# A change to a kernel

A Trainium2 kernel in raw Bass. Each change is traced through the code before it is run; then its result is given, and at the end why.

## The inputs

From the reference program:

~~~python
kernel_name = 'mk_seq_preln_d1_jaxref_r4_22fa54'
~~~

The reference program's inputs, by name, type and shape:

~~~text
L0_attn_hidden_states: float32 [8, 512, 256]
L0_attn_Wq: float32 [256, 256]
L0_attn_Wk: float32 [256, 256]
L0_attn_Wv: float32 [256, 256]
L0_attn_Wo: float32 [256, 256]
L0_attn_rel_emb: float32 [32, 16]
L0_ffn_gate_w: float32 [7, 256]
L0_ffn_expert_bias: float32 [7]
L0_ffn_sw1: float32 [256, 256]
L0_ffn_sb1: float32 [256]
L0_ffn_sw2: float32 [256, 256]
L0_ffn_sb2: float32 [256]
L0_ffn_rw1: float32 [7, 256, 256]
L0_ffn_rb1: float32 [7, 256]
L0_ffn_rw2: float32 [7, 256, 256]
L0_ffn_rb2: float32 [7, 256]
~~~

## The kernel

This version passes the check below. Parts that the changes do not touch are left out, as marked.

~~~python
from contextlib import ExitStack
import concourse.bass as bass
from concourse import mybir
F32 = mybir.dt.float32
F32R = mybir.dt.float32r
BF16 = mybir.dt.bfloat16
U32 = mybir.dt.uint32
ALU = mybir.AluOpType
ACT = mybir.ActivationFunctionType
P = 128
B, S, D = 8, 512, 256
H, DH = 16, 16
TT = S // P
MC = D // P
HG, HPG = 4, 4
# ... lines 16 to 18 left out
NB = 32
FAR = 91
NE = 8
NR = 7
# ... lines 23 to 25 left out
VLEN = 1024
TW = 896
BW = 2 * (FAR - 1) + P
KQ = 64
# ... lines 30 to 35 stand in the diff
def band_start(kt):
    return S - 1 - (FAR - 1) - (P - 1) - P * kt
def band(kt):
    return max(0, band_start(kt)), min(S, band_start(kt) + BW)
DW = B // 2 * H * S // P
def den_rows(t, stride, width, late, lead=0):
    return bass.AP(t.tensor, lead + late * (B // 2 * H * stride), [[stride, B // 2 * H], [width, S // width], [1, width]])
def raw(t):
    return t.bitcast(F32)
def wait_apart(engine, passed, sem, value):
    engine.wait_ge(sem, value)
    if not isinstance(value, int):
        engine.sem_inc(passed, 1)
def split_weights(dve, src, hi, lo, done, count):
    dve.tensor_copy(hi, src).then_inc(done, 1)
    dve.wait_ge(done, count + 1)
    dve.tensor_tensor(lo, src, hi, ALU.subtract).then_inc(done, 1)
    return count + 2
def layer_kernel(nc, x, wqT, wkT, wvT, woT, rel_emb, gateT, expert_bias, w1, b1, w2, b2,
                 by_distance, far_table, key_rows, out):
    x_t = x.rearrange("b (t p) d -> b p t d", p=P)
# ... lines 57 to 59 left out
    q_dram = dram("q_parts", (B, HG, HPG, DH, 2, S), F32)
    k_dram = dram("k_parts", (B, HG, HPG, DH, 2, S), F32)
    v_dram = dram("v_rows", (B, HG, P, TT * HPG * DH), F32)
    ctx_dram = dram("ctx", (B, HG, P, S), F32)
    bias_dram = dram("bias_by_distance", (H, VLEN), F32)
    bias_parts_dram = dram("bias_parts_by_distance", (2, H, VLEN), F32)
    rden_dram = dram("inverse_denominators", (B, H, S), F32)
    far_dram = dram("bias_far", (H, KF, S), F32)
    top = ExitStack()
    with top:
        def mk(ctx):
            return (lambda n, s, d: ctx.enter_context(nc.sbuf_tensor(n, s, d)),
                    lambda n, s, d: ctx.enter_context(nc.psum_tensor(n, s, d)),
                    lambda n: ctx.enter_context(nc.semaphore(n)))
        sb, _, sem = mk(top)
        ident = sb("ident", [P, P], F32)
# ... lines 76 to 142 stand in the diff
        nonlocal count
        ins.then_inc(chain, 1)
        count = count + 1
        wait_apart(pool, passed, chain, count)
# ... lines 147 to 150 left out
    link(pool.tensor_scalar(tmp[:, 1, :], tmp[:, 1, :], -0.5, 1.5, ALU.mult, ALU.add))
    return count, pool.tensor_tensor(rstd, rstd, tmp[:, 1, :], ALU.mult)
# ... lines 153 to 164 stand in the diff
        rtmp = sb("rtmp", [P, 2, TT], F32)
        rstd = sb("rstd", [P, 2, TT], F32)
        xh = sb("xh", [P, TT, D], F32)
        xT = sb("xT", [P, 2, 2, MC, S], F32R)
        qk = sb("qk", [P, 4, 2, S], F32R)
        vs = sb("vs", [P, HG, TT, HPG * DH], F32)
# ... lines 171 to 191 stand in the diff
                        sp.dma_start(xt[:, par], x_t[b + 2]).then_inc(x_loaded[par], 16)
                    for m in range(4):
                        wait_apart(sp, passed, qk_lo, 4 * b + m + 1)
                        dst = (q_dram, k_dram)[m // 2]
                        hg = 2 * (m % 2)
                        sp.dma_start(dst[b, hg:hg + 2].rearrange("g h d a s -> (g h d) a s"),
                                     raw(qk[:, m])).then_inc(qk_out[m], 16)
# ... lines 199 to 215 stand in the diff
                    _, last = rsqrt_steps(pool, passed, mv[:, par], half[:], rstd[:, par], rtmp, chain, 5 * b)
                    last.then_inc(rstd_done, 1)
                with pool.Fori(0, B // 2) as i:
                    for par in range(2):
# ... lines 220 to 229 stand in the diff
                        dve.wait_ge(var_done, 4 * b)
                    for t in range(TT):
                        dve.bn_stats(stats[:, t], xt[:, par, t]).then_inc(st_done, 1)
# ... lines 233 to 235 left out
                def normalise(b, par, first):
                    dve.wait_ge(rstd_done, b + 1)
                    if not first:
                        dve.wait_ge(xT_mm, 2 * b)
                    for t in range(TT):
                        ins = dve.tensor_scalar(xh[:, t], xt[:, par, t], mv[:, par, t, 0:1], rstd[:, par, t:t + 1],
                                                ALU.subtract, ALU.mult)
                        ins.then_inc(xh_done, 1)
                def normalised_lo(b, par):
                    for c in range(MC):
                        dve.wait_ge(hiT, 2 * b + c + 1)
                        dve.tensor_tensor(xT[:, par, 1, c], pT[:, c], xT[:, par, 0, c], ALU.subtract).then_inc(loT, 1)
                def slot(b, par, i, one, two):
                    for m in range(4):
                        if m == 2 and one:
                            normalise(b + 1, 1 - par, False)
                        dve.wait_ge(qk_hi, 4 * b + m + 1)
                        dve.scalar_tensor_tensor(out=qk[:, m, 1], in0=pQ[:, m % 2, ORDER[m // 2]], scalar=SCALE if m < 2 else 1.0,
                                                 in1=qk[:, m, 0], op0=ALU.mult, op1=ALU.subtract).then_inc(qk_lo, 1)
                    if one:
                        normalised_lo(b + 1, 1 - par)
# ... lines 257 to 266 stand in the diff
                slot(B - 1, 1, 3, False, False)
            @block.scalar
            def _(act):
                def normalised_hi(b, par):
                    for c in range(MC):
                        act.wait_ge(xT_mm, 2 * b + c + 1)
                        act.activation(xT[:, par, 0, c], pT[:, c], ACT.Copy).then_inc(hiT, 1)
                def slot(b, par, one, first=False):
                    for m in range(4):
                        act.wait_ge(qk_mm, 4 * b + m + 1)
                        if not first:
                            act.wait_ge(qk_out[m], 16 * b)
                        act.activation(qk[:, m, 0], pQ[:, m % 2, ORDER[m // 2]], ACT.Copy,
                                       scale=SCALE if m < 2 else 1.0).then_inc(qk_hi, 1)
                    if one:
                        normalised_hi(b + 1, 1 - par)
                    if not first:
                        act.wait_ge(v_out, 16 * b)
                    for t2 in range(2):
# ... lines 286 to 293 stand in the diff
                        slot(2 * i + par, par, True)
                slot(B - 2, 0, True)
                slot(B - 1, 1, False)
            @block.tensor
            def _(pe):
                def turn(b, par, first=False):
# ... lines 300 to 302 left out
                    for c in range(MC):
                        for t in range(TT):
                            ins = pe.transpose(pT[:, c, P * t:P * t + P], xh[:, t, P * c:P * c + P], ident[:])
                        ins.then_inc(xT_mm, 1)
                def slot(b, par, one, first=False):
                    pe.wait_ge(loT, 2 * b + 2)
                    for m in range(4):
# ... lines 310 to 312 left out
                        for k, (c, (a, z)) in enumerate((c, hl) for c in range(MC) for hl in HL):
                            ins = pe.matmul(pQ[:, m % 2], w_p[:, a, w, c, P * h:P * h + P], xT[:, par, z, c],
                                            start=k == 0, stop=k == 5)
                        ins.then_inc(qk_mm, 1)
                    if one:
                        turn(b + 1, 1 - par)
                    for t2 in range(2):
                        if not first:
                            pe.wait_ge(v_done, 2 * b + t2 - 1)
                        for u in range(2):
                            t = 2 * t2 + u
                            for k, (c, (a, z)) in enumerate((c, hl) for c in range(MC) for hl in HL):
# ... lines 325 to 332 stand in the diff
                    for par in range(2):
# ... lines 334 to 354 stand in the diff
        nmax = sb("nmax", [P, 2, TT, 2], F32)
        nparts = sb("nparts", [P, 2, TT, 2, KM], BF16)
# ... lines 357 to 375 stand in the diff
            "s_mm", "max_done", "split_done", "nchain", "m_turned", "m_copied"))
        e_mm, biased, exp_done, pv_done, ones_set, v_ready, evac = (sem(n) for n in (
# ... lines 378 to 380 left out
        PLACES = [*range(TURN1 + 1), "pair 1", *range(TURN1 + 1, TURN0 + 1), "pair 0", *range(TURN0 + 1, 16)]
        BANK = {what: k % 3 for k, what in enumerate(PLACES)}
# ... lines 383 to 430 stand in the diff
                    if not (first and u < 2):
                        wait_apart(sp, passed, evac, s - 1)
                        store_ctx(quad - (1 if u < 2 else 0), (u + 2) % 4, u % 2)
# ... lines 434 to 455 stand in the diff
                        for par in range(2):
                            wait_apart(sp, passed, c_out[par], 16 * (NI // 2 - 2))
                        sp.dma_start(den[:], den_rows(ctx_dram, 2 * DH * S, DW, 0, DH * S)).then_inc(den_ld, 16)
                    if u == 3:
                        wait_apart(sp, passed, den_inv, 1)
                        sp.dma_start(den_rows(rden_dram, S, DW, 0), den[:]).then_inc(rden_out, 16)
# ... lines 462 to 466 left out
                wait_apart(sp, passed, rden_out, 16)
            @block.gpsimd
            def _(pool):
# ... lines 470 to 473 left out
                def split(m, pair):
# ... lines 475 to 480 left out
                    pool.tensor_tensor(nrest[:, pair], nmax[:, pair], out[:, :, :, 0], ALU.subtract).then_inc(nchain, 1)
# ... lines 482 to 484 left out
                    pool.tensor_tensor(out[:, :, :, 2], nrest[:, pair], out[:, :, :, 1], ALU.subtract).then_inc(split_done, 1)
                with pool.Fori(0, QUADS) as i:
                    for u in range(4):
# ... lines 488 to 490 left out
                        wait_apart(pool, passed, v_ld[u], 16 * (i + 1))
                        wait_apart(pool, passed, pv_done, PV0 + 4 * m - 4)
                        pool.tensor_copy(v_aug[:, u % 2, :, :, 0:DH],
# ... lines 494 to 501 stand in the diff
                    if new and t == 0:
                        dve.wait_ge(near_ld[j], 16 * (quad + 1))
# ... lines 504 to 508 left out
                    lead = P * t
# ... lines 510 to 512 left out
                def add_band(n, u, quad, r):
# ... lines 514 to 518 left out
                    lead = a - band_start(t)
                    dve.tensor_tensor(pE[:, t, a:z], pE[:, t, a:z], bandV[:, j, lead:lead + z - a],
                                      ALU.add).then_inc(biased, 1)
                def slot(n, u, quad, last=False):
                    for r in range(16):
                        ahead, unit = divmod(16 + r + LEAD, 16)
                        if not (last and u + ahead > 3):
                            maxima(n + ahead, quad + (u + ahead) // 4, u + ahead == 4, unit)
                        if r in BY_VECTOR:
                            add_band(n, u, quad, r)
# ... lines 529 to 541 left out
            def _(act):
# ... lines 543 to 572 left out
                def copy_ctx(n, par, stores):
# ... lines 574 to 576 left out
                    act.activation(ctx_sb[:, par], pC[:, ORDER[0]], ACT.Copy).then_inc(evac, 1)
# ... lines 578 to 581 left out
                with act.Fori(1, QUADS - 1) as i:
                    for u in range(4):
                        slot(4 * i + u, u, i)
                for u in range(4):
                    slot(NI - 4 + u, u, QUADS - 1, last=True)
                copy_ctx(NI - 2, 0, NI // 2 - 1)
                copy_ctx(NI - 1, 1, NI // 2 - 1)
            @block.tensor
# ... lines 590 to 596 stand in the diff
                        pe.wait_ge(qk_ld[r], 16 * 9 * rounds)
                    await_bank(m, unit, HELD[unit])
                    pe.matmul(pS[:, BANK[unit]], q_st[0:KQ, r, j, P * t:P * t + P], k_st[0:KQ, r, j],
# ... lines 600 to 608 left out
                def turn_max(m, pair, scored):
# ... lines 610 to 612 left out
                    for t in range(TT):
                        ins = pe.matmul(pS[0:2 * KM, BANK[f"pair {pair}"], P * t:P * t + P],
# ... lines 615 to 634 left out
                def values(n, par, t, first=False):
# ... lines 636 to 640 left out
                    for j in range(HPG):
                        ins = pe.matmul(pC[32 * j:32 * j + 32], v_aug[:, par, t, j], prob[:, par, 4 * j + t],
                                        start=t == 0, stop=t == TT - 1, skip_group_check=True)
                    ins.then_inc(pv_done, 1)
                def slot(n, u, quad, first=False, last=False):
                    for r in range(16):
                        j, t = r // 4, r % 4
                        ahead, unit = divmod(16 + r + LEAD, 16)
                        if not (last and u + ahead > 3):
                            scores(n + ahead, (u + ahead) % 4, quad + 1 + (u + ahead) // 4, unit // 4, unit % 4)
                        exponents(n, u, j, t, quad, u, first and u == 0)
                        if r == TURN1 - LEAD:
                            turn_max(n, 1, None if last and u == 3 else n + 1)
                        if r == TURN0 - LEAD and not (last and u == 3):
                            turn_max(n + 1, 0, n + 1)
                        if t == 3 and not (first and u == 0):
                            values(n - 1, (u + 1) % 2, j, first and u == 1)
# ... lines 658 to 663 left out
                with pe.Fori(1, QUADS - 1) as i:
                    for u in range(4):
                        slot(4 * i + u, u, i)
                for u in range(4):
                    slot(NI - 4 + u, u, QUADS - 1, last=True)
                for t in range(TT):
                    values(NI - 1, 1, t)
# ... lines 671 to 690 stand in the diff
        cT = sb("cT", [P, 2, MC, S], F32R)
        stats = sb("stats2", [P, TT, 6], F32)
# ... lines 693 to 709 left out
        h_f = sb("h_f", [P, 2, 2, S], F32)
        h_p = sb("h_p", [P, 2, 2, 2, S], F32R)
# ... lines 712 to 723 stand in the diff
            for par in range(2):
                batch(par, par, 0, par == 0, False)
            with eng.Fori(1, B // 2 - 1) as i:
                for par in range(2):
                    batch(2 * i + par, par, i, False, False)
            for par in range(2):
                batch(B - 2 + par, par, B // 2 - 1, False, par == 1)
# ... lines 731 to 739 stand in the diff
                        sp.dma_start(cn[:, c], rows[0]).then_inc(s["cn_ld"], 16)
                        sp.dma_start(rb[:, c], bass.AP(rden_dram.tensor, b * (H * S) + c * (H // MC * S),
# ... lines 742 to 760 stand in the diff
                sp.dma_start(den_rows(rden_dram, S, DW, 1), den[:]).then_inc(s["rden_out"], 16)
                wait_apart(sp, passed, s["rden_out"], 16)
                def batch(b, par, i, first, last):
                    if not (isinstance(b, int) and b >= B - 2):
                        wait_apart(sp, passed, s["c_lo"], 2 * b + 4)
                        load(b + 2)
                    wait_apart(sp, passed, s["acc"], 32 * b + 32)
                    sp.dma_start(g["out_t"][b], x1[:, par]).then_inc(st[par], 16)
                    if not (isinstance(b, int) and b >= B - 2):
                        wait_apart(sp, passed, st[par], 16 * (i + 1))
                        sp.dma_start(x1[:, par], g["x_t"][b + 2]).then_inc(x_ld[par], 16)
# ... lines 772 to 775 left out
            def _(pool):
                pool.memset(half[:], -0.5).then_inc(s["half_set2"], 1)
                pool.memset(lgT[:], -BIG).then_inc(s["lg_set"], 1)
                for e in range(NE):
                    pool.memset(number[:, e:e + 1], float(e)).then_inc(s["numbered"], 1)
                wait_apart(pool, passed, s["half_set2"], 1)
                def inverse_deviation(b):
                    wait_apart(pool, passed, s["var2"], 4 * b + 4)
                    _, ins = rsqrt_steps(pool, passed, mv, half[:], rstd[:], rtmp, s["chain2"], 5 * b)
                    ins.then_inc(s["rstd2d"], 1)
                inverse_deviation(0)
                with pool.Fori(1, B) as b:
                    inverse_deviation(b)
            @block.vector
            def _(dve):
                def weights_lo(k):
                    dve.wait_ge(s["w_hi"], k + 1)
                    dve.tensor_tensor((w1p, w2p)[k % 2][:, k // 2, 1], wst[:, k % WS], (w1p, w2p)[k % 2][:, k // 2, 0],
                                      ALU.subtract).then_inc(s["w_lo"], 1)
                def context(b):
                    dve.wait_ge(s["cn_ld"], 16 * 2 * MC * (b + 1))
                    dve.tensor_tensor(cn[:], cn[:], rb[:], ALU.mult).then_inc(s["c_ready"], 1)
# ... lines 798 to 813 left out
                def normalise(b, par):
                    dve.wait_ge(s["rstd2d"], b + 1)
                    for t in range(TT):
                        dve.tensor_scalar(xh[:, t], x1[:, par, t], mv[:, t, 0:1], rstd[:, t:t + 1],
                                          ALU.subtract, ALU.mult).then_inc(s["xh2d"], 1)
# ... lines 819 to 878 left out
                def add(b, par, e, first):
                    n = NE * b + e
                    for t in range(TT):
                        if t % 2 == 0:
                            dve.wait_ge(s["d_mm"], 2 * n + t // 2 + 1)
                        row = x1[:, par, t]
                        if not (first and e == 0):
                            dve.wait_ge(s["acc"], 4 * n + t - 3)
                        dve.scalar_tensor_tensor(out=row, in0=pD[:, t // 2, t % 2], scalar=combine[:, par, t, e:e + 1],
                                                 in1=row, op0=ALU.mult, op1=ALU.add).then_inc(s["acc"], 1)
# ... lines 889 to 894 left out
                            mix(b + 1, 1 - par, i + par, e)
                for k in range(4):
# ... lines 897 to 903 stand in the diff
                dve.wait_ge(s["numbered"], NE)
                for stage in range(NE):
                    mix(0, 0, 0, stage)
                    for k in range(4 + 2 * stage, min(6 + 2 * stage, 2 * NE)):
                        weights_lo(k)
# ... lines 909 to 911 left out
            def _(act):
                def weights_hi(k):
                    act.wait_ge(wst_ld[k % WS], 16 * (k // WS + 1))
                    act.activation((w1p, w2p)[k % 2][:, k // 2, 0], wst[:, k % WS], ACT.Copy).then_inc(s["w_hi"], 1)
# ... lines 916 to 1037 left out
        far = 8 + (np.log(f / np.float32(8)) / np.float32(math.log(16)) * np.float32(8)).astype(np.int32)
# ... lines 1039 to 1046 left out
    near = hot(bucket(np.where(used, d, 0)), used)
    far_b, far_u = np.zeros((TT, S), np.int64), np.zeros((TT, S), bool)
    q = np.arange(S)
    for kt in range(TT):
# ... lines 1051 to 1053 left out
    rows = np.zeros((KM + KF, S), np.float32)
# ... lines 1055 to 1064 left out
    near, far, rows = bucket_tables()
# ... lines 1066 to 1085 left out
~~~

## The check

Each version is built for the chip and then run in the instruction-level simulator with its race detector on. The run must end, and the outputs must be finite and agree with the reference within bounds. A version can fail by a data race, a semaphore race, a deadlock, NaN or inf, wrong values, a read of memory that it has not written, or a refusal by the build. The simulator fills memory that was never written with NaN and refuses most reads of bytes that still belong to an earlier tile. The race detector takes semaphore waits and drains, with what follows from them, as order. Queue order serves between TensorE's matmuls and transposes, except in the row-tile case below; on another engine it does not order a compute instruction's write after an earlier compute instruction's read, whatever the distance. It also counts as data races, when nothing orders them, two engines on one PSUM bank and 32-partition quadrant, reads included; two matmuls from different row tiles of one tiling mode into one bank and quadrant; and two Pool instructions in which different Q7 cores both read or both write the same 16 partitions, the cores being counted from each operand's start partition. A wait on an engine's compute instruction covers its earlier compute instructions. Most reads of SBUF or PSUM bytes last written under another tensor's name are refused, padding included.

## Change 1, to the kernel above

~~~diff
--- before.py
+++ after.py
@@ -30,6 +30,8 @@
 KM = 3
 KF = 8
 KS = KQ + KM + KF
+RING = 4
+WS = 4
 BY_VECTOR = (2, 5, 6, 9, 13, 14)
 ORDER = (slice(None, None, -1), slice(None))
 HL = ((0, 0), (0, 1), (1, 0))
@@ -76,67 +78,65 @@
         ident_r = sb("ident_r", [P, P], F32R)
         ident_b = sb("ident_b", [P, P], BF16)
         passed = sem("passed")
-        prepare(nc, mk, locals())
-        project(nc, mk, locals())
-        attend(nc, mk, locals())
+        wst = sb("wst", [P, WS, MC, D], F32)
+        x1 = sb("x1", [P, 2, TT, D], F32)
+        wo_f = sb("wo_f", [P, MC, D], F32)
+        ga_f = sb("ga_f", [P, MC, NR], F32)
+        eb = sb("eb", [NR, 1], F32)
+        b1s = sb("b1s", [P, NE, 2], F32)
+        b2s = sb("b2s", [NE, D], F32)
+        wst_ld = [sem(f"wst_ld{k}") for k in range(WS)]
+        x_ld = [sem("x_ld0"), sem("x_ld1")]
+        small_ld = sem("small_ld")
+        with ExitStack() as ctx:
+            sb, _, sem = mk(ctx)
+            near = sb("near", [P, HPG, TW], F32)
+            bandT = sb("bandT", [P, HPG, 2, BW], F32R)
+            bandV = sb("bandV", [P, HPG, BW], F32)
+            q_st = sb("q_st", [P, RING, HPG, S], F32R)
+            k_st = sb("k_st", [P, RING, HPG, S], F32R)
+            v_raw = sb("v_raw", [P, RING, TT * HPG * DH], F32)
+            near_ld = [sem(f"near_loaded{j}") for j in range(HPG)]
+            band_ld = [sem(f"band_loaded{j}") for j in range(HPG)]
+            bandV_ld = [sem(f"bandV_loaded{j}") for j in range(HPG)]
+            qk_ld = [sem(f"qk_loaded{r}") for r in range(RING)]
+            v_ld = [sem(f"v_loaded{r}") for r in range(RING)]
+            rows_set = sem("rows_set")
+            loads = attention_loads(locals())
+            project(nc, mk, locals())
+            attend(nc, mk, locals())
         finish(nc, mk, locals())
-def prepare(nc, mk, g):
-    ident, ident_r, ident_b = g["ident"], g["ident_r"], g["ident_b"]
-    passed = g["passed"]
-    with ExitStack() as ctx:
-        sb, ps, sem = mk(ctx)
-        rel = sb("rel", [NB, H], F32)
-        hot = sb("hot", [NB, VLEN + TT * S], F32)
-        bias_sb = sb("bias_sb", [H, VLEN], F32)
-        parts_sb = sb("parts_sb", [H, 2, VLEN], F32R)
-        far_sb = sb("far_sb", [H, 2, TT * S], F32R)
-        acc = ps("acc_bias", [H, 6, 512], F32)
-        loaded, zeroed, id_done, mm, cp, st = (sem(n) for n in (
-            "loaded", "zeroed", "id_done", "bias_mm", "bias_copied", "bias_stored"))
-        with nc.Block() as block:
-            @block.sync
-            def _(sp):
-                sp.dma_start(rel[:], g["rel_emb"]).then_inc(loaded, 16)
-                sp.dma_start(hot[:, 0:VLEN], g["by_distance"]).then_inc(loaded, 16)
-                sp.dma_start(hot[:, VLEN:], g["far_table"]).then_inc(loaded, 16)
-                wait_apart(sp, passed, cp, 10)
-                sp.dma_start(g["bias_dram"], bias_sb[:]).then_inc(st, 16)
-                for part in range(2):
-                    sp.dma_start(g["bias_parts_dram"][part], raw(parts_sb[:, part, :])).then_inc(st, 16)
-                    sp.dma_start(g["far_dram"][:, part * TT:(part + 1) * TT, :],
-                                 raw(far_sb[:, part, :]).rearrange("h (k s) -> h k s", k=TT)).then_inc(st, 16)
-                wait_apart(sp, passed, st, 80)
-            @block.gpsimd
-            def _(pool):
-                pool.memset(ident[:], 0.0).then_inc(zeroed, 1)
-                wait_apart(pool, passed, zeroed, 1)
-                pool.affine_select(out=ident[:], in_=ident[:], compare_op=ALU.not_equal, fill=1.0,
-                                   base=0, pattern=[[-1, P]], channel_multiplier=1).then_inc(id_done, 1)
-            @block.tensor
-            def _(pe):
-                pe.wait_ge(loaded, 48)
-                for c in range(6):
-                    pe.matmul(acc[:, c, :], rel[:], hot[:, 512 * c:512 * c + 512],
-                              start=True, stop=True).then_inc(mm, 1)
-            @block.vector
-            def _(dve):
-                dve.wait_ge(id_done, 1)
-                dve.tensor_copy(ident_r[:], ident[:]).then_inc(cp, 1)
-                dve.tensor_copy(ident_b[:], ident[:]).then_inc(cp, 1)
-                dve.wait_ge(mm, 6)
-                for c in range(2):
-                    dve.tensor_copy(bias_sb[:, 512 * c:512 * c + 512], acc[:, c, :]).then_inc(cp, 1)
-                dve.tensor_copy(parts_sb[:, 0, :].rearrange("h (c n) -> h c n", c=2), acc[:, 0:2, :]).then_inc(cp, 1)
-                dve.tensor_copy(far_sb[:, 0, :].rearrange("h (c n) -> h c n", c=4), acc[:, 2:6, :]).then_inc(cp, 1)
-                dve.wait_ge(cp, 6)
-                for c in range(2):
-                    dve.tensor_tensor(parts_sb[:, 1, 512 * c:512 * c + 512], acc[:, c, :],
-                                      parts_sb[:, 0, 512 * c:512 * c + 512], ALU.subtract).then_inc(cp, 1)
-                for c in range(2):
-                    dve.tensor_tensor(far_sb[:, 1, 1024 * c:1024 * c + 1024].rearrange("h (c n) -> h c n", c=2),
-                                      acc[:, 2 + 2 * c:4 + 2 * c, :],
-                                      far_sb[:, 0, 1024 * c:1024 * c + 1024].rearrange("h (c n) -> h c n", c=2),
-                                      ALU.subtract).then_inc(cp, 1)
+def attention_loads(g):
+    near, bandT, bandV, q_st, k_st, v_raw = (g[n] for n in ("near", "bandT", "bandV", "q_st", "k_st", "v_raw"))
+    near_ld, band_ld, bandV_ld, qk_ld, v_ld = (g[n] for n in ("near_ld", "band_ld", "bandV_ld", "qk_ld", "v_ld"))
+    q_dram, k_dram, v_dram = g["q_dram"], g["k_dram"], g["v_dram"]
+    def window(t, lead, start, rows, width):
+        return bass.AP(t.tensor, lead + start, [[1, rows], [1, width]])
+    def load_near(sp, quad, j):
+        head = (quad // 2) * HPG + j
+        sp.dma_start(near[:, j], window(g["bias_dram"], head * VLEN, 0, P, TW)).then_inc(near_ld[j], 16)
+    def load_band(sp, quad, j):
+        for a in range(2):
+            lead = ((quad // 2) * HPG + j) * VLEN + a * H * VLEN
+            sp.dma_start(raw(bandT[:, j, a]), window(g["bias_parts_dram"], lead, band_start(0), P, BW)
+                         ).then_inc(band_ld[j], 16)
+    def load_band_whole(sp, quad, j):
+        head = (quad // 2) * HPG + j
+        sp.dma_start(bandV[:, j], window(g["bias_dram"], head * VLEN, band_start(0), P, BW)
+                     ).then_inc(bandV_ld[j], 16)
+    def load_step(sp, quad, r):
+        b, hg = 4 * (quad % 2) + r, quad // 2
+        for a in range(2):
+            for z in range(2):
+                row = (2 * a + z) * DH
+                sp.dma_start(raw(q_st[row:row + DH, r]), q_dram[b, hg, :, :, a].rearrange("h d s -> d h s")
+                             ).then_inc(qk_ld[r], 16)
+                sp.dma_start(raw(k_st[row:row + DH, r]), k_dram[b, hg, :, :, z].rearrange("h d s -> d h s")
+                             ).then_inc(qk_ld[r], 16)
+        far = bass.AP(g["far_dram"].tensor, (quad // 2) * (HPG * KF * S), [[S, KF], [KF * S, HPG], [1, S]])
+        sp.dma_start(raw(q_st[KQ + KM:KS, r]), far).then_inc(qk_ld[r], 16)
+        sp.dma_start(v_raw[:, r], v_dram[b, hg]).then_inc(v_ld[r], 16)
+    return {"near": load_near, "band": load_band, "band_whole": load_band_whole, "step": load_step}
 def rsqrt_steps(pool, passed, mv, half, rstd, tmp, chain, count):
     var = mv[:, :, 1]
     def link(ins):
@@ -153,12 +153,12 @@
 def project(nc, mk, g):
     ident = g["ident"]
     x_t, q_dram, k_dram, v_dram = g["x_t"], g["q_dram"], g["k_dram"], g["v_dram"]
-    passed = g["passed"]
+    passed, loads, k_st = g["passed"], g["loads"], g["k_st"]
     with ExitStack() as ctx:
         sb, ps, sem = mk(ctx)
-        w_f = sb("w_f", [P, 3, MC, D], F32)
+        w_f, xt = g["wst"][:, 0:3], g["x1"]
+        hot = g["near"][0:NB].rearrange("p j w -> p (j w)")[:, 0:VLEN + TT * S]
         w_p = sb("w_p", [P, 2, 3, MC, D], F32R)
-        xt = sb("xt", [P, 2, TT, D], F32)
         stats = sb("stats", [P, TT, 6], F32)
         mv = sb("mv", [P, 2, TT, 2], F32)
         half = sb("half", [P, TT], F32)
@@ -171,21 +171,31 @@
         pT = ps("pT", [P, MC, S], F32)
         pQ = ps("pQ", [P, 2, S], F32)
         pV = ps("pV", [P, 2, 2, D], F32)
-        w_loaded, w_split = sem("w_loaded"), sem("w_split")
+        w_loaded, w_hi, w_lo = sem("w_loaded"), sem("w_hi"), sem("w_lo")
         x_loaded = [sem("x_loaded0"), sem("x_loaded1")]
         half_set = sem("half_set")
         st_done, var_done, chain, rstd_done = (sem(n) for n in ("st_done", "var_done", "chain1", "rstd_done"))
         xh_done, xT_mm, hiT, loT = (sem(n) for n in ("xh_done", "xT_mm", "xT_hi", "xT_lo"))
         qk_mm, qk_hi, qk_lo, v_mm, v_done = (sem(n) for n in ("qk_mm", "qk_hi", "qk_lo", "v_mm", "v_copied"))
+        rel = sb("rel", [NB, 2 * H], F32)
+        bias_sb = sb("bias_sb", [64, S], F32)
+        parts_sb = sb("parts_sb", [64, 2, S], F32R)
+        far_sb = sb("far_sb", [P, 2, S], F32R)
+        rows_f = sb("rows_f", [KM + KF, S], F32)
+        rows_r = sb("rows_r", [KM + KF, S], F32R)
+        pB = ps("pB", [P, 2, S], F32)
+        rel_zero, rel_loaded, hot_loaded, rows_loaded, bias_mm, bias_hi, bias_done, bias_stored, id_zero, id_done = (
+            sem(n) for n in ("rel_zero", "rel_loaded", "hot_loaded", "rows_loaded", "bias_mm", "bias_hi", "bias_done",
+                             "bias_stored", "id_zero", "id_done"))
         qk_out = [sem(f"qk_out{m}") for m in range(4)]
         v_out = sem("v_out")
         with nc.Block() as block:
             @block.sync
             def _(sp):
+                sp.dma_start(xt[:, 0], x_t[0]).then_inc(x_loaded[0], 16)
                 for n, w in enumerate((g["wqT"], g["wkT"], g["wvT"])):
                     sp.dma_start(w_f[:, n], w.rearrange("(c p) f -> p c f", p=P)).then_inc(w_loaded, 16)
-                for par in range(2):
-                    sp.dma_start(xt[:, par], x_t[par]).then_inc(x_loaded[par], 16)
+                sp.dma_start(xt[:, 1], x_t[1]).then_inc(x_loaded[1], 16)
                 def slot(b, par, i, load):
                     if load:
                         wait_apart(sp, passed, xh_done, 4 * b + 4)
@@ -199,17 +209,45 @@
                     wait_apart(sp, passed, v_done, 2 * b + 2)
                     sp.dma_start(v_dram[b].rearrange("g p x -> p g x"),
                                  vs[:].rearrange("p g t e -> p g (t e)")).then_inc(v_out, 16)
-                with sp.Fori(0, B // 2 - 1) as i:
+                slot(0, 0, 0, True)
+                wait_apart(sp, passed, bias_done, 6)
+                for c in range(2):
+                    rows = slice(32 * c, 32 * c + H)
+                    sp.dma_start(g["bias_dram"][:, S * c:S * c + S], bias_sb[rows]).then_inc(bias_stored, 16)
+                    sp.dma_start(g["bias_parts_dram"].rearrange("a h v -> h a v")[:, :, S * c:S * c + S],
+                                 raw(parts_sb[rows])).then_inc(bias_stored, 16)
+                for kt in range(TT):
+                    sp.dma_start(g["far_dram"].rearrange("h (a k) s -> k h a s", a=2)[kt],
+                                 raw(far_sb[32 * kt:32 * kt + H])).then_inc(bias_stored, 16)
+                slot(1, 1, 0, True)
+                sp.dma_start(raw(k_st[KQ:KS]).rearrange("p r j s -> p (r j) s"),
+                             raw(rows_r[:]).unsqueeze(1).to_broadcast([KM + KF, RING * HPG, S])).then_inc(g["rows_set"], 16)
+                wait_apart(sp, passed, bias_stored, 128)
+                for j in range(HPG):
+                    loads["near"](sp, 0, j)
+                with sp.Fori(1, B // 2 - 1) as i:
                     for par in range(2):
                         slot(2 * i + par, par, i, True)
-                for par in range(2):
-                    slot(B - 2 + par, par, 3, False)
+                for m in range(4):
+                    wait_apart(sp, passed, qk_out[m], 64)
+                wait_apart(sp, passed, v_out, 64)
+                loads["step"](sp, 0, 0)
+                slot(B - 2, 0, 3, False)
+                for j in range(HPG):
+                    loads["band"](sp, 0, j)
+                    loads["band_whole"](sp, 0, j)
+                slot(B - 1, 1, 3, False)
                 for m in range(4):
                     wait_apart(sp, passed, qk_out[m], 16 * B)
                 wait_apart(sp, passed, v_out, 16 * B)
             @block.gpsimd
             def _(pool):
+                pool.memset(rel[:], 0.0).then_inc(rel_zero, 1)
                 pool.memset(half[:], -0.5).then_inc(half_set, 1)
+                pool.memset(ident[:], 0.0).then_inc(id_zero, 1)
+                wait_apart(pool, passed, id_zero, 1)
+                pool.affine_select(out=ident[:], in_=ident[:], compare_op=ALU.not_equal, fill=1.0,
+                                   base=0, pattern=[[-1, P]], channel_multiplier=1).then_inc(id_done, 1)
                 wait_apart(pool, passed, half_set, 1)
                 def slot(b, par):
                     wait_apart(pool, passed, var_done, 4 * b + 4)
@@ -220,10 +258,21 @@
                         slot(2 * i + par, par)
             @block.vector
             def _(dve):
-                dve.wait_ge(w_loaded, 48)
-                count = 0
-                for n in range(3):
-                    count = split_weights(dve, w_f[:, n], w_p[:, 0, n], w_p[:, 1, n], w_split, count)
+                def weights_lo():
+                    for n in range(3):
+                        dve.wait_ge(w_hi, n + 1)
+                        dve.tensor_tensor(w_p[:, 1, n], w_f[:, n], w_p[:, 0, n], ALU.subtract).then_inc(w_lo, 1)
+                def bias():
+                    dve.wait_ge(bias_hi, 1)
+                    dve.tensor_copy(bias_sb[:], pB[0:64, 0]).then_inc(bias_done, 1)
+                    dve.tensor_tensor(parts_sb[:, 1], pB[0:64, 0], parts_sb[:, 0], ALU.subtract).then_inc(bias_done, 1)
+                    dve.wait_ge(bias_hi, 2)
+                    dve.tensor_tensor(far_sb[:, 1], pB[:, 1], far_sb[:, 0], ALU.subtract).then_inc(bias_done, 1)
+                    dve.wait_ge(rows_loaded, 16)
+                    dve.tensor_copy(rows_r[:], rows_f[:]).then_inc(bias_done, 1)
+                    dve.wait_ge(id_done, 1)
+                    dve.tensor_copy(g["ident_r"][:], ident[:]).then_inc(bias_done, 1)
+                    dve.tensor_copy(g["ident_b"][:], ident[:]).then_inc(bias_done, 1)
                 def statistics(b, par, i):
                     dve.wait_ge(x_loaded[par], 16 * (i + 1))
                     if not (isinstance(b, int) and b == 0):
@@ -257,10 +306,14 @@
                     if two:
                         statistics(b + 2, par, i + 1)
                 statistics(0, 0, 0)
+                normalise(0, 0, True)
+                weights_lo()
+                normalised_lo(0, 0)
                 statistics(1, 1, 0)
-                normalise(0, 0, True)
-                normalised_lo(0, 0)
-                with dve.Fori(0, B // 2 - 1) as i:
+                slot(0, 0, 0, True, True)
+                bias()
+                slot(1, 1, 0, True, True)
+                with dve.Fori(1, B // 2 - 1) as i:
                     for par in range(2):
                         slot(2 * i + par, par, i, True, True)
                 slot(B - 2, 0, 3, True, False)
@@ -286,8 +339,19 @@
                         act.wait_ge(v_mm, 2 * b + t2 + 1)
                         act.activation(vs[:, :, 2 * t2:2 * t2 + 2, :].rearrange("p g t e -> p t g e"),
                                        pV[:, t2].rearrange("p t (g e) -> p t g e", g=HG), ACT.Copy).then_inc(v_done, 1)
+                act.wait_ge(rel_zero, 1)
+                act.dma_start(rel[:, 0:H], g["rel_emb"]).then_inc(rel_loaded, 16)
+                act.dma_start(hot[:, 0:VLEN], g["by_distance"]).then_inc(hot_loaded, 16)
+                act.dma_start(hot[:, VLEN:], g["far_table"]).then_inc(hot_loaded, 16)
+                act.dma_start(rows_f[:], g["key_rows"]).then_inc(rows_loaded, 16)
+                act.wait_ge(w_loaded, 48)
+                for n in range(3):
+                    act.activation(w_p[:, 0, n], w_f[:, n], ACT.Copy).then_inc(w_hi, 1)
                 normalised_hi(0, 0)
                 slot(0, 0, True, True)
+                act.wait_ge(bias_mm, 1)
+                act.activation(parts_sb[:, 0], pB[0:64, 0], ACT.Copy).then_inc(bias_hi, 1)
+                act.activation(far_sb[:, 0], pB[:, 1], ACT.Copy).then_inc(bias_hi, 1)
                 slot(1, 1, True)
                 with act.Fori(1, B // 2 - 1) as i:
                     for par in range(2):
@@ -325,8 +389,17 @@
                                 ins = pe.matmul(pV[:, t2, u], xT[:, par, a, c, P * t:P * t + P], w_p[:, z, 2, c],
                                                 start=k == 0, stop=k == 5)
                         ins.then_inc(v_mm, 1)
-                pe.wait_ge(w_split, 6)
+                pe.wait_ge(id_done, 1)
                 turn(0, 0, True)
+                pe.wait_ge(rel_loaded, 16)
+                pe.wait_ge(hot_loaded, 32)
+                for c in range(2):
+                    pe.matmul(pB[32 * c:32 * c + 32, 0], rel[:], hot[:, S * c:S * c + S], start=True, stop=True)
+                for kt in range(TT):
+                    ins = pe.matmul(pB[32 * kt:32 * kt + 32, 1], rel[:], hot[:, VLEN + S * kt:VLEN + S * kt + S],
+                                    start=True, stop=True)
+                ins.then_inc(bias_mm, 1)
+                pe.wait_ge(w_lo, 3)
                 slot(0, 0, True, True)
                 slot(1, 1, True)
                 with pe.Fori(1, B // 2 - 1) as i:
@@ -334,21 +407,17 @@
                         slot(2 * i + par, par, True)
                 slot(B - 2, 0, True)
                 slot(B - 1, 1, False)
+def load_weights(sp, g, k):
+    w = (g["w1"], g["w2"])[k % 2][k // 2]
+    sp.dma_start(g["wst"][:, k % WS], w.rearrange("(c p) n -> p c n", p=P)).then_inc(g["wst_ld"][k % WS], 16)
 def attend(nc, mk, g):
     ident_r, ident_b = g["ident_r"], g["ident_b"]
-    q_dram, k_dram, v_dram, ctx_dram = g["q_dram"], g["k_dram"], g["v_dram"], g["ctx_dram"]
-    rden_dram = g["rden_dram"]
+    ctx_dram, rden_dram, loads = g["ctx_dram"], g["rden_dram"], g["loads"]
+    near, bandT, bandV, q_st, k_st, v_raw = (g[n] for n in ("near", "bandT", "bandV", "q_st", "k_st", "v_raw"))
+    near_ld, band_ld, bandV_ld, qk_ld, v_ld = (g[n] for n in ("near_ld", "band_ld", "bandV_ld", "qk_ld", "v_ld"))
     passed = g["passed"]
     with ExitStack() as ctx:
         sb, ps, sem = mk(ctx)
-        RING = 4
-        near = sb("near", [P, HPG, TW], F32)
-        bandT = sb("bandT", [P, HPG, 2, BW], F32R)
-        q_st = sb("q_st", [P, RING, HPG, S], F32R)
-        k_st = sb("k_st", [P, RING, HPG, S], F32R)
-        rows_f = sb("rows_f", [KM + KF, S], F32)
-        rows_r = sb("rows_r", [KM + KF, S], F32R)
-        v_raw = sb("v_raw", [P, RING, TT * HPG * DH], F32)
         v_aug = sb("v_aug", [P, 2, TT, HPG, 32], F32)
         prob = sb("prob", [P, 2, HPG * TT, S], F32)
         sums = sb("sums", [P, 4, S], BF16)
@@ -357,19 +426,12 @@
         nrest = sb("nrest", [P, 2, TT, 2], F32)
         mrow = sb("mrow", [2 * KM, 2, S], F32R)
         ctx_sb = sb("ctx_sb", [P, 2, S], F32)
-        bandV = sb("bandV", [P, HPG, BW], F32)
         den = sb("den_early", [P, DW], F32)
         den_ld, den_inv = sem("den_loaded"), sem("den_inverted")
         rden_out = sem("rden_out1")
         pS = ps("pS", [P, 3, S], F32)
         pE = ps("pE", [P, 4, S], F32)
         pC = ps("pC", [P, S], F32)
-        rows_loaded, rows_cast, rows_set = sem("rows_loaded"), sem("rows_cast"), sem("rows_set")
-        near_ld = [sem(f"near_loaded{j}") for j in range(HPG)]
-        band_ld = [sem(f"band_loaded{j}") for j in range(HPG)]
-        bandV_ld = [sem(f"bandV_loaded{j}") for j in range(HPG)]
-        qk_ld = [sem(f"qk_loaded{r}") for r in range(RING)]
-        v_ld = [sem(f"v_loaded{r}") for r in range(RING)]
         m_ld = [sem("mrow_loaded0"), sem("mrow_loaded1")]
         c_out = [sem("ctx_out0"), sem("ctx_out1")]
         s_mm, max_done, split_done, nchain, turned, m_copied = (sem(n) for n in (
@@ -383,48 +445,11 @@
         HELD = {what: PLACES[k - 3] for k, what in enumerate(PLACES)}
         def added(n, r):
             return len(BY_VECTOR) * n + sum(k < r for k in BY_VECTOR)
-        def window(t, lead, start, rows, width):
-            return bass.AP(t.tensor, lead + start, [[1, rows], [1, width]])
         with nc.Block() as block:
             @block.sync
             def _(sp):
-                def load_near(quad, j):
-                    head = (quad // 2) * HPG + j
-                    sp.dma_start(near[:, j], window(g["bias_dram"], head * VLEN, 0, P, TW)).then_inc(near_ld[j], 16)
-                def load_band(quad, j):
-                    for a in range(2):
-                        lead = ((quad // 2) * HPG + j) * VLEN + a * H * VLEN
-                        sp.dma_start(raw(bandT[:, j, a]), window(g["bias_parts_dram"], lead, band_start(0), P, BW)
-                                     ).then_inc(band_ld[j], 16)
-                def load_band_whole(quad, j):
-                    head = (quad // 2) * HPG + j
-                    sp.dma_start(bandV[:, j], window(g["bias_dram"], head * VLEN, band_start(0), P, BW)
-                                 ).then_inc(bandV_ld[j], 16)
-                def load_step(quad, r):
-                    b, hg = 4 * (quad % 2) + r, quad // 2
-                    for a in range(2):
-                        for z in range(2):
-                            row = (2 * a + z) * DH
-                            sp.dma_start(raw(q_st[row:row + DH, r]), q_dram[b, hg, :, :, a].rearrange("h d s -> d h s")
-                                         ).then_inc(qk_ld[r], 16)
-                            sp.dma_start(raw(k_st[row:row + DH, r]), k_dram[b, hg, :, :, z].rearrange("h d s -> d h s")
-                                         ).then_inc(qk_ld[r], 16)
-                    far = bass.AP(g["far_dram"].tensor, (quad // 2) * (HPG * KF * S), [[S, KF], [KF * S, HPG], [1, S]])
-                    sp.dma_start(raw(q_st[KQ + KM:KS, r]), far).then_inc(qk_ld[r], 16)
-                    sp.dma_start(v_raw[:, r], v_dram[b, hg]).then_inc(v_ld[r], 16)
-                sp.dma_start(rows_f[:], g["key_rows"]).then_inc(rows_loaded, 16)
-                wait_apart(sp, passed, rows_cast, 1)
-                for r in range(RING):
-                    for j in range(HPG):
-                        sp.dma_start(raw(k_st[KQ:KS, r, j]), raw(rows_r[:])).then_inc(rows_set, 16)
-                for r in range(RING):
-                    load_step(0, r)
-                    if r == 0:
-                        for j in range(HPG):
-                            load_near(0, j)
-                        for j in range(HPG):
-                            load_band(0, j)
-                            load_band_whole(0, j)
+                for r in range(1, RING):
+                    loads["step"](sp, 0, r)
                 def store_ctx(quad, r, par):
                     sp.dma_start(ctx_dram[4 * (quad % 2) + r, quad // 2], ctx_sb[:, par]).then_inc(c_out[par], 16)
                 def slot(s, u, quad, first=False, load=True):
@@ -434,22 +459,31 @@
                     if u == 2 and load:
                         for j in range(HPG):
                             wait_apart(sp, passed, max_done, MAX0 + 16 * (s + 1) + 4 * j + 4)
-                            load_near(quad + 1, j)
+                            loads["near"](sp, quad + 1, j)
                     if u == 3 and load:
                         for j in range(HPG):
                             wait_apart(sp, passed, e_mm, 16 * s + 4 * j + 4)
-                            load_band(quad + 1, j)
+                            loads["band"](sp, quad + 1, j)
                             wait_apart(sp, passed, biased, added(s, 4 * j + 4))
-                            load_band_whole(quad + 1, j)
+                            loads["band_whole"](sp, quad + 1, j)
                     if load:
                         wait_apart(sp, passed, e_mm, 16 * s + 16)
                         wait_apart(sp, passed, v_ready, s + 1)
-                        load_step(quad + 1, u)
+                        loads["step"](sp, quad + 1, u)
                 for u in range(4):
                     slot(u, u, 0, first=True)
                 with sp.Fori(1, QUADS - 1) as i:
                     for u in range(4):
                         slot(4 * i + u, u, i)
+                sp.dma_start(g["wo_f"][:], g["woT"].rearrange("(c p) o -> p c o", p=P)).then_inc(g["small_ld"], 16)
+                sp.dma_start(g["ga_f"][:], g["gateT"].rearrange("(c p) e -> p c e", p=P)).then_inc(g["small_ld"], 16)
+                sp.dma_start(g["eb"][:], g["expert_bias"].rearrange("(e o) -> e o", o=1)).then_inc(g["small_ld"], 16)
+                sp.dma_start(g["b1s"][:], g["b1"]).then_inc(g["small_ld"], 16)
+                sp.dma_start(g["b2s"][:], g["b2"]).then_inc(g["small_ld"], 16)
+                for par in range(2):
+                    sp.dma_start(g["x1"][:, par], g["x_t"][par]).then_inc(g["x_ld"][par], 16)
+                for k in range(WS):
+                    load_weights(sp, g, k)
                 for u in range(4):
                     slot(NI - 4 + u, u, QUADS - 1, load=False)
                     if u == 1:
@@ -494,8 +528,6 @@
                                          v_raw[:, u].rearrange("p (t h e) -> p t h e", t=TT, h=HPG)).then_inc(v_ready, 1)
             @block.vector
             def _(dve):
-                dve.wait_ge(rows_loaded, 16)
-                dve.tensor_copy(rows_r[:], rows_f[:]).then_inc(rows_cast, 1)
                 dve.sem_inc(max_done, MAX0)
                 def maxima(m, quad, new, r):
                     j, t = r // 4, r % 4
@@ -590,7 +622,7 @@
             def _(pe):
                 pe.sem_inc(pv_done, PV0)
                 pe.sem_inc(turned, TURNED0)
-                pe.wait_ge(rows_set, 16 * RING * HPG)
+                pe.wait_ge(g["rows_set"], 16)
                 def scores(m, r, rounds, j, t):
                     unit = 4 * j + t
                     if unit == 0:
@@ -671,20 +703,14 @@
 def finish(nc, mk, g):
     passed, ident = g["passed"], g["ident"]
     ctx_dram, rden_dram = g["ctx_dram"], g["rden_dram"]
+    wst, x1, wo_f, ga_f, eb, b1s, b2s = (g[n] for n in ("wst", "x1", "wo_f", "ga_f", "eb", "b1s", "b2s"))
+    wst_ld, x_ld, small_ld = g["wst_ld"], g["x_ld"], g["small_ld"]
     with ExitStack() as ctx:
         sb, ps, sem = mk(ctx)
-        WS = 8
-        wst = sb("wst", [P, WS, MC, D], F32)
-        wo_f = sb("wo_f", [P, MC, D], F32)
         wo_p = sb("wo_p", [P, 2, MC, D], F32R)
-        ga_f = sb("ga_f", [P, MC, NR], F32)
         ga_p = sb("ga_p", [P, 2, MC, NR], F32R)
-        eb = sb("eb", [NR, 1], F32)
-        b1s = sb("b1s", [P, NE, 2], F32)
-        b2s = sb("b2s", [NE, D], F32)
         w1p = sb("w1p", [P, NE, 2, MC, HID], F32R)
         w2p = sb("w2p", [P, NE, 2, MC, D], F32R)
-        x1 = sb("x1", [P, 2, TT, D], F32)
         cn = sb("cn", [P, MC, S], F32)
         rb = sb("rb", [P, MC, S], F32)
         den = sb("den_late", [P, DW], F32)
@@ -712,12 +738,10 @@
         pU = ps("pU", [P, 2, 2, S], F32)
         pD = ps("pD", [P, 2, 2, D], F32)
         pX = ps("pX", [P, 2, S], F32)
-        names = ("small_ld den_ld den_inv rden_out cn_ld w_hi w_lo wo_split half_set2 lg_set numbered c_ready c_hi "
+        names = ("den_ld den_inv rden_out cn_ld w_hi w_lo wo_split half_set2 lg_set numbered c_ready c_hi "
                  "c_lo wo_mm x1_add st2 var2 chain2 rstd2d xh2d xT2_mm xT2_hi xT2_lo g_mm g_copied gT_mm lg_done "
                  "gap_done ex_done chosen u_mm h_done h_hi h_lo d_mm acc c_turn cT_done").split()
         s = {n: sem(n) for n in names}
-        wst_ld = [sem(f"wst_ld{k}") for k in range(WS)]
-        x_ld = [sem("x_ld0"), sem("x_ld1")]
         st = [sem("out_st0"), sem("out_st1")]
         CH = 18
         def pairs(eng, batch):
@@ -731,9 +755,6 @@
         with nc.Block() as block:
             @block.sync
             def _(sp):
-                def weights(k):
-                    w = (g["w1"], g["w2"])[k % 2][k // 2]
-                    sp.dma_start(wst[:, k % WS], w.rearrange("(c p) n -> p c n", p=P)).then_inc(wst_ld[k % WS], 16)
                 def load(b):
                     for c in range(MC):
                         rows = ctx_dram[b, 2 * c:2 * c + 2].rearrange("g (h two r) s -> two (g h) r s", two=2, r=DH)
@@ -742,19 +763,10 @@
                                                        [[S, H // MC], [0, DH], [1, S]])).then_inc(s["cn_ld"], 16)
                 load(0)
                 sp.dma_start(den[:], den_rows(ctx_dram, 2 * DH * S, DW, 1, DH * S)).then_inc(s["den_ld"], 16)
-                for k in range(4):
-                    weights(k)
-                sp.dma_start(wo_f[:], g["woT"].rearrange("(c p) o -> p c o", p=P)).then_inc(s["small_ld"], 16)
-                sp.dma_start(ga_f[:], g["gateT"].rearrange("(c p) e -> p c e", p=P)).then_inc(s["small_ld"], 16)
-                sp.dma_start(eb[:], g["expert_bias"].rearrange("(e o) -> e o", o=1)).then_inc(s["small_ld"], 16)
-                sp.dma_start(b1s[:], g["b1"]).then_inc(s["small_ld"], 16)
-                sp.dma_start(b2s[:], g["b2"]).then_inc(s["small_ld"], 16)
-                for par in range(2):
-                    sp.dma_start(x1[:, par], g["x_t"][par]).then_inc(x_ld[par], 16)
                 for k in range(4, 2 * NE):
                     if k >= WS:
                         wait_apart(sp, passed, s["w_lo"], k - WS + 1)
-                    weights(k)
+                    load_weights(sp, g, k)
                 wait_apart(sp, passed, s["c_lo"], 2)
                 load(1)
                 wait_apart(sp, passed, s["den_inv"], 1)
@@ -897,7 +909,7 @@
                     weights_lo(k)
                 dve.wait_ge(s["den_ld"], 16)
                 dve.reciprocal(den[:], den[:]).then_inc(s["den_inv"], 1)
-                dve.wait_ge(s["small_ld"], 80)
+                dve.wait_ge(small_ld, 80)
                 n = split_weights(dve, wo_f[:], wo_p[:, 0], wo_p[:, 1], s["wo_split"], 0)
                 split_weights(dve, ga_f[:], ga_p[:, 0], ga_p[:, 1], s["wo_split"], n)
                 dve.wait_ge(s["lg_set"], 1)
~~~

### Trace

**Step 1. The hunks in order.**
- Constants: `RING = 4` and `WS = 4` become module-level; `WS` was 8.
- `layer_kernel`: `wst`, `x1`, `wo_f`, `ga_f`, `eb`, `b1s`, `b2s` and `wst_ld`, `x_ld`, `small_ld` move outermost. `near`, `bandT`, `bandV`, `q_st`, `k_st`, `v_raw` and their semaphores span `project` and `attend`. `prepare` goes; `attention_loads` appears.
- `project`: `w_f`, `xt`, `hot` alias `wst`, `x1`, `near`; new `rel`, `bias_sb`, `parts_sb`, `far_sb`, `rows_f`, `rows_r`, PSUM `pB`; SP, Pool, DVE, ACT and PE streams reordered; early attention loads.
- `attend`: first loads removed, finish's loads added before the last quad.
- `finish`: uses the shared buffers; weight loads wait on `w_lo` from k = 4.

**Step 2. Space.** Outer: 512+512+256+8192+8192+2048+56+4+64+1024 = 20860 bytes per partition. Middle: 14336+9856+4928+32768+32768+4096 = 98752. Attend: 4096+65536+4096+64+96+64+4096+4096+1024 = 83168. The sum is 202780, about 198 KiB. The Trainium skill's SBUF page gives about 208 KiB usable on trn2, so it fits. Project adds about 67952 to 119612, which is less. Its PSUM is pT 2, pQ 2, pV 2, pB 2: exactly 8 banks.

**Step 3. The aliases.** `hot` takes VLEN + TT*S = 3072 of 4*896 = 3584 columns, on 32 partitions. The tensor's name stays `near`, so a later read of it is not under another name. `wst[:, 0:3]` is [P, 3, MC, D] as `w_f` was, and `x1` has the shape of `xt`. The first write to each precedes its read: `x_loaded`, `w_loaded` 48 and `hot_loaded` 32 are all full counts.

**Step 4. Does PE read `rel` fully written?** Pool memsets all 32 columns and increments `rel_zero`. ACT waits for it, then loads columns 0 to 15; PE waits `rel_loaded` 16. Columns 16 to 31 are zeros, so each matmul fills 32 output partitions. Outputs sit at partitions 0 and 32 of bank 0 and 0, 32, 64, 96 of bank 1. These are distinct column tiles with one row tile (K = 32 at partition 0), so the row-tile rule is not touched. Each has `start=True, stop=True`, and the zero region is bank by quadrant, so none clears another. All 64 partitions read from bank 0 and all 128 from bank 1 are written.

**Step 5. Bank conflicts on `pB`.** ACT waits `bias_mm` 1, which is on the last bias matmul. ACT reads bank 0 (`bias_hi` 1), then bank 1 (`bias_hi` 2). DVE reads bank 0 after 1 and bank 1 after 2. While DVE is in bank 0, ACT can only be in bank 1. Closed by `dve.wait_ge(bias_hi, 2)`. Each DVE subtract has one PSUM input and one SBUF input, starting at partition 0.

**Step 6. The bias stores.** `bias_done` reaches 6 through copy, parts, far, rows_r, ident_r, ident_b. SP's wait for 6 therefore also covers ACT's halves, through `bias_hi`. Stores: 2*2 + 4 = 8 DMAs, 128, matching the wait. `"h (a k) s -> k h a s"` with a = 2 puts part a, table kt at row 4a + kt, as the removed `far_dram[:, part * TT:...]` did. `near` loads come after that 128, and PE's read of `hot` is ordered through `bias_mm`, `bias_hi` and `bias_done`. No conflict on those bytes.

**Step 7. First trips for a deadlock.** Pool sets `ident`; PE's `turn(0, 0, True)` follows `id_done` and the normalised batch 0. ACT loads, waits 48, makes three high halves, then `normalised_hi(0, 0)`. DVE does statistics, normalise, `weights_lo`, `normalised_lo`. PE runs bias matmuls and waits `w_lo` 3, which implies `w_hi` 3. ACT's slot 0 needs PE and DVE's slot 0 only; DVE's `statistics(2, 0, 1)` needs `x_loaded[0]` 32, which SP issues at `xh_done` 4. DVE's `bias()` follows ACT's two copies after ACT's slot 0. SP waits `bias_done` after storing batch 0 and before loading batch 3; DVE needs batch 3 only at the end of slot 1, after `bias()`. No cycle. The loops resume at i = 1 with batches 2 to 5, then 6 and 7, and the parity counts agree.

**Step 8. Can `qk_out[m] >= 64` be met by mixed DMAs?** The DMA page warns of this when several in-flight DMAs share a semaphore. ACT waits `qk_out[m]` 16*b before overwriting `qk[:, m, 0]`, and SP's store b follows `qk_lo` for b. So only one store per m is in flight; at store 5 the count is known to be at least 80. `v_out` is held likewise by ACT's wait. Batch 0 has landed before `loads["step"](sp, 0, 0)`, and `far_dram` was covered by 128.

**Step 9. `rows_r` freed while its DMA may run.** The broadcast into `k_st[KQ:KS]` increments `rows_set`; project's end has no wait on `rows_set`, and same-queue issue is not completion. Which attend write lands on those bytes? Project's tensors put `rows_r` at about 65904 to 67952 past the middle group, if addresses are handed out in order. Attend has `v_aug` to 4096 and `prob` to 69632, so the bytes lie in `prob[:, 1, 14..15]`. The printed names and semaphores show `prob` filled as the exponents that PE's `e_mm` precedes; the exact ACT lines are left out. PE's first instruction of substance comes after `pe.wait_ge(g["rows_set"], 16)`, so those writes are ordered. The other project reads in flight are waited for: 128 on `bias_stored`, 16*B on the outputs. It closes.

**Step 10. Early loads.** `band`, `near` and step 0 write buffers with no earlier use except `hot`. Attend loads steps 1 to 3; the counts per semaphore equal the old ones. In attend, `wst` and `x1` are overwritten after project's readers have ended. `small_ld` gets five increments of 16, and DVE waits for 80.

**Step 11. `WS = 4` in finish.** For k = 4 SP waits `w_lo` 1, for k = 15 `w_lo` 12. DVE's stage s handles weights 4+2s and 5+2s after `mix`; weight 5+2s needs `weights_lo(1 + 2s)`, done a stage earlier or in the first four. SP now holds back `load(1)` until `weights_lo(11)`, after stage 3. `mix(0, ...)` works on batch 0, whose context is loaded by `load(0)`; the body of `mix` and ACT's order are left out. Slot reuse is safe: `w_lo` follows `w_hi` and DVE's own read.

**Step 12. Names.** Project adds semaphores "w_hi" and "w_lo", and finish has the same names later. The lifetimes do not overlap; the Trainium skill does not say whether a repeated name is refused.

**Step 13. Forecast.** No certain fault appears. The riskiest access is the late read of `rows_r`, closed by PE's wait on `rows_set` before anything fills `prob`. The remaining doubt lies in the left-out lines and in the repeated names. A pass is forecast.

Verdict before the run: it passes the check (chance of passing: 75 in 100).

### Result

The version passed the check.

## Why change 1 passed

A near version failed with a data race:

~~~text
PsumBankConflict: PSUM bank conflict (core 0): DVE READ(pB) and the earlier Activation READ(pB) both use PSUM bank 6, partitions 0-31, and nothing orders them: the earlier instruction is Activation instruction #18 and engine DVE is only synchronized with Activation instructions through #15.
Prior Instruction I-667 : ACT Activation wait:S[bias_mm]>=1 out=[dt.float32r@parts_sb_set:[[1024, 64], [1, 512]]] in=[dt.float32@pB_set:[[1024, 64], [1, 512]], 0, 1, 0] func=ActivationFunctionType.Copy  update:S[bias_hi]++1
Current Instruction I-425 : DVE TensorCopy wait:S[bias_mm]>=1 out=[dt.float32@bias_sb_set:[[512, 64], [1, 512]]] in=[dt.float32@pB_set:[[1024, 64], [1, 512]]]  update:S[bias_done]++1
~~~

From that version to this one:

~~~diff
--- before.py
+++ after.py
@@ -264,8 +264,8 @@
                         dve.tensor_tensor(w_p[:, 1, n], w_f[:, n], w_p[:, 0, n], ALU.subtract).then_inc(w_lo, 1)
                 def bias():
-                    dve.wait_ge(bias_mm, 1)
+                    dve.wait_ge(bias_hi, 1)
                     dve.tensor_copy(bias_sb[:], pB[0:64, 0]).then_inc(bias_done, 1)
+                    dve.tensor_tensor(parts_sb[:, 1], pB[0:64, 0], parts_sb[:, 0], ALU.subtract).then_inc(bias_done, 1)
                     dve.wait_ge(bias_hi, 2)
-                    dve.tensor_tensor(parts_sb[:, 1], pB[0:64, 0], parts_sb[:, 0], ALU.subtract).then_inc(bias_done, 1)
                     dve.tensor_tensor(far_sb[:, 1], pB[:, 1], far_sb[:, 0], ALU.subtract).then_inc(bias_done, 1)
                     dve.wait_ge(rows_loaded, 16)
~~~

The easiest place to break is the first read of `pB`. ACT's `act.activation(parts_sb[:, 0], pB[0:64, 0], ACT.Copy)` and DVE's `dve.tensor_copy(bias_sb[:], pB[0:64, 0])` read the same bank and quadrants. Two reads still count as a conflict: the stated check includes reads, and the Trainium skill's PSUM page reports that ScalarE and VectorE reads on one bank and quadrant raised `PSUM_COLLISION` on trn2.

In the near version both instructions waited only for `S[bias_mm]>=1`, so PE's finish released both. The message pairs I-667, Activation instruction #18, with I-425. It places both in PSUM bank 6, partitions 0-31, and says DVE is synchronized only through Activation #15.

Here `bias()` on DVE begins with `dve.wait_ge(bias_hi, 1)`. That count comes from I-667's own increment, so bank 0 of `pB` is free when DVE arrives. The subtract into `parts_sb[:, 1]` can follow at once, because the same wait covers ACT's write of `parts_sb[:, 0]`. `dve.wait_ge(bias_hi, 2)` then stands before the only DVE read of `pB[:, 1]`, after ACT's second copy. ACT thus stays at least one bank ahead throughout. The simulator found no fault in this version; its behaviour on a chip is not run.

The trace in hindsight. Step 5 decided it, naming both banks and both waits.

False words: Step 5, "ACT can only be in bank 1": ACT may already be past `pB`, in `slot(1, 1, True)`. Step 7, "needs PE and DVE's slot 0 only": `normalise(1, ...)` there also waits for Pool through `rstd_done` 2. Step 11, "done a stage earlier": `weights_lo(1 + 2s)` runs two stages earlier for s from 2; for s of 0 and 1 it is among the first four. Step 10, "no earlier use except `hot`": the `rows_r` broadcast has already been issued into `k_st[KQ:KS]`; step 0 writes only partitions 0 to 63 of `k_st`, so the bytes are disjoint. None changes the outcome.

Step 9 rested on an assumed layout and left-out ACT lines, Step 11 on the unseen `mix`. The pass settles Step 12's doubt over repeated semaphore names and shows no fault in Step 9's late read.

To carry over. When a change gives two engines reads of one PSUM bank and quadrant, check that the second is ordered after the first, as here by a wait on the first reader's own increment, not just after the matmul that released both.
